# Reordering of the cross-block instruction schedule: where the next block's transposes, the previous block's layers 2 and 3, and the gram, move and pair stages sit among the layer-1 steps

A Trainium2 kernel in raw Bass, reviewed for correctness before it was run.

## The reference

~~~python
import numpy as np
import jax
import jax.numpy as jnp
def _softmax(x, axis=-1):
    return jax.nn.softmax(x, axis=axis)
def _gelu(x):
    return jax.nn.gelu(x, approximate=True)
def _silu(x):
    return jax.nn.silu(x)
def _sigmoid(x):
    return jax.nn.sigmoid(x)
def _layernorm(x, axis=-1, eps=1e-05):
    m = jnp.mean(x, axis=axis, keepdims=True)
    v = jnp.var(x, axis=axis, keepdims=True)
    return (x - m) / jnp.sqrt(v + eps)
def _scatter_add(tgt, idx, src, axis=0):
    return tgt.at[idx].add(src)
def _segment_sum(src, seg, n):
    return jax.ops.segment_sum(src, seg, n)
kernel_name = 'mk_rec_standalone_d1_rec_r8_79e6eb'
def setup_inputs(seed: int=0):
    np.random.seed(seed)
    _w = jnp.asarray
    def _rec_inputs():
        import jax
        import jax.numpy as jnp
        _rk = jax.random.key(seed)
        r_x = jax.random.randint(jax.random.fold_in(_rk, 1), (1024, 32), 0, 1000, jnp.int32)
        return r_x
    r_x = _rec_inputs()
    def _L0_rec_setup():
        import jax, jax.numpy as jnp
        import numpy as np
        F = 32
        V = 1000
        D = 64
        B = 1024
        P = F * (F - 1) // 2
        IN = F * D + P
        H1, H2, OUT = (1024, 512, 1000)
        key = jax.random.key(seed)
        ks = jax.random.split(key, 8)
        x = jax.random.randint(ks[0], (B, F), 0, V)
        emb_tables = jax.random.normal(ks[1], (F, V, D), dtype=jnp.float32) * 0.05
        W1 = jax.random.normal(ks[2], (IN, H1), dtype=jnp.float32) * (1.0 / np.sqrt(IN))
        b1 = jnp.zeros((H1,), dtype=jnp.float32)
        W2 = jax.random.normal(ks[3], (H1, H2), dtype=jnp.float32) * (1.0 / np.sqrt(H1))
        b2 = jnp.zeros((H2,), dtype=jnp.float32)
        W3 = jax.random.normal(ks[4], (H2, OUT), dtype=jnp.float32) * (1.0 / np.sqrt(H2))
        b3 = jnp.zeros((OUT,), dtype=jnp.float32)
        return {'x': x, 'emb_tables': emb_tables, 'W1': W1, 'b1': b1, 'W2': W2, 'b2': b2, 'W3': W3, 'b3': b3}
    _L0_rec_all = _L0_rec_setup()
    _L0_rec_in = {k: v for k, v in _L0_rec_all.items() if k in ('emb_tables', 'W1', 'b1', 'W2', 'b2', 'W3', 'b3')}
    del _L0_rec_all
    return {'r_x': r_x, 'L0_rec_emb_tables': _L0_rec_in['emb_tables'], 'L0_rec_W1': _L0_rec_in['W1'], 'L0_rec_b1': _L0_rec_in['b1'], 'L0_rec_W2': _L0_rec_in['W2'], 'L0_rec_b2': _L0_rec_in['b2'], 'L0_rec_W3': _L0_rec_in['W3'], 'L0_rec_b3': _L0_rec_in['b3']}
def reference(r_x, L0_rec_emb_tables, L0_rec_W1, L0_rec_b1, L0_rec_W2, L0_rec_b2, L0_rec_W3, L0_rec_b3):
    import jax
    import jax.numpy as jnp
    def _L0_rec_ref(x, emb_tables, W1, b1, W2, b2, W3, b3):
        import jax, jax.numpy as jnp
        import numpy as np
        F = 32
        V = 1000
        D = 64
        B = 1024
        P = F * (F - 1) // 2
        IN = F * D + P
        H1, H2, OUT = (1024, 512, 1000)
        e = emb_tables[jnp.arange(F)[None, :], x]
        gram = jnp.einsum('bid,bjd->bij', e, e)
        iu, ju = jnp.triu_indices(F, k=1)
        cross = gram[:, iu, ju]
        h = jnp.concatenate([e.reshape(B, F * D), cross], axis=1)
        h = jax.nn.relu(h @ W1 + b1)
        h = jax.nn.relu(h @ W2 + b2)
        logits = h @ W3 + b3
        return jax.nn.sigmoid(logits)
    y = _L0_rec_ref(r_x, L0_rec_emb_tables, L0_rec_W1, L0_rec_b1, L0_rec_W2, L0_rec_b2, L0_rec_W3, L0_rec_b3)
    return y
_drawn_inputs = setup_inputs
def setup_inputs(seed=0):
    import zlib
    import numpy as np
    out = dict(_drawn_inputs(seed))
    spreads = {'L0_rec_b1': (0.0, 0.384), 'L0_rec_b2': (0.0, 0.312), 'L0_rec_b3': (0.0, 0.1)}
    factors = {'L0_rec_emb_tables': 5.513, 'L0_rec_W1': 5.502}
    for name, (base, spread) in spreads.items():
        noise = np.random.default_rng([zlib.crc32(name.encode()), seed]).standard_normal(out[name].shape)
        drawn = base * np.exp(spread * noise) if base else spread * noise
        out[name] = jnp.asarray(drawn.astype(out[name].dtype))
    for name, factor in factors.items():
        out[name] = (out[name] * factor).astype(out[name].dtype)
    return out
~~~

## The kernel before

This version passed the check below.

~~~python
import concourse.bass as bass
from concourse import mybir
from contextlib import ExitStack
P = 128
B, F, V, D = 1024, 32, 1000, 64
H1, H2, OUT = 1024, 512, 1000
NB = 256
BLOCKS = B // NB
BT = NB // P
KT = F * D // P
KP = KT // 2
QB = NB // 4
GROUPS = QB // 16
CROSS = 4
GROW = F + F // 2
OT = 125
RAWS = 4
RING = 4
XRING = 16
AHEAD = 3
LOADS_AHEAD = 6
def schedule():
    def emb(n, first, last):
        for k in range(first, last):
            yield ("emb", n, k)
    def l2(n, k):
        yield ("l2", n, k)
        if k % 2 == 1:
            yield ("h2", n, k // 2)
    def l3(n, k):
        yield ("l3", n, k)
        yield ("out", n, k)
    yield ("tr", 0, 0)
    yield ("tr", 0, 1)
    for n in range(BLOCKS):
        if n == 0:
            for m in range(2, KP - 1):
                yield from emb(n, 2 * m - 4, 2 * m - 2)
                yield ("tr", n, m)
            yield from emb(n, 10, 11)
            yield ("tr", n, KP - 1)
            yield from emb(n, 11, 12)
        else:
            for k in range(4):
                yield from emb(n, k, k + 1)
                yield ("tr", n, k + 2)
                yield from l2(n - 1, k)
            yield from emb(n, 4, 5)
            yield ("tr", n, 6)
            yield from emb(n, 5, 6)
            yield ("tr", n, 7)
            yield from l3(n - 1, 0)
            yield from l3(n - 1, 1)
            yield from emb(n, 6, 8)
        yield ("gram", n)
        if n == 0:
            yield from emb(n, 12, 13)
        else:
            yield from emb(n, 8, 11)
        yield ("move", n)
        if n > 0:
            yield from l3(n - 1, 2)
            yield from emb(n, 11, 14)
        else:
            yield from emb(n, 13, 14)
        yield ("pairs", n)
        yield from emb(n, 14, 16)
        yield ("pair", n, 0)
        if n + 1 < BLOCKS:
            yield ("tr", n + 1, 0)
        yield ("pair", n, 1)
        yield ("pair", n, 2)
        if n + 1 < BLOCKS:
            yield ("tr", n + 1, 1)
        yield ("pair", n, 3)
        yield ("h1", n)
        if n > 0:
            yield from l3(n - 1, 3)
    for k in range(4):
        yield from l2(BLOCKS - 1, k)
    for k in range(4):
        yield from l3(BLOCKS - 1, k)
def recsys_kernel(nc, x, tables, w1, b1, w2, b2, w3, b3, ident_in, out):
    fp32, fp32r, i32 = mybir.dt.float32, mybir.dt.float32r, mybir.dt.int32
    ALU = mybir.AluOpType
    ACT = mybir.ActivationFunctionType
    ITEMS = list(schedule())
    STEPS = [item for item in ITEMS if item[0] in ("emb", "pair", "l2", "l3")]
    STEP = {item: u for u, item in enumerate(STEPS)}
    OUTS = [item for item in ITEMS if item[0] == "out"]
    def used_after(*item):
        return STEP[item] + 1
    def outs_before(item):
        return sum(ITEMS.index(o) < ITEMS.index(item) for o in OUTS)
    gd = nc.dram_tensor("gram_scratch", [4 * F, GROW, QB], fp32, kind="Internal").ap()
    ctx = ExitStack()
    with ctx:
        def sb(name, shape, dt):
            return ctx.enter_context(nc.sbuf_tensor(name, shape, dt))
        def pb(name, shape, dt):
            return ctx.enter_context(nc.psum_tensor(name, shape, dt))
        def sem(name):
            return ctx.enter_context(nc.semaphore(name))
        xi = sb("xi", [P, BLOCKS * BT, F], i32)
        offs = sb("offs", [P, BLOCKS * BT, F], i32)
        idx = sb("idx", [P, BLOCKS * BT, F], i32)
        ident = sb("ident", [P, P], fp32)
        b1s = sb("b1s", [P, H1 // P], fp32)
        b2s = sb("b2s", [P, H2 // P], fp32)
        b3s = sb("b3s", [OT, OUT // OT], fp32)
        warm = sb("warm", [OT, 1], fp32)
        gap = sb("gap", [P, 96], i32)
        emb = sb("emb", [P, 2, KT, BT, 2 * D], fp32)
        xhi = sb("xhi", [P, XRING, NB], fp32r)
        xlo = sb("xlo", [P, XRING, NB], fp32r)
        z = sb("z", [P, P // 4, 4, F], fp32)
        dg = sb("dg", [P, F, QB], fp32)
        gc = sb("gc", [P, 4, CROSS, QB], fp32)
        gchi = sb("gchi", [P, CROSS, NB], fp32r)
        gclo = sb("gclo", [P, CROSS, NB], fp32r)
        h1f = sb("h1f", [P, H1 // P, NB], fp32)
        h1hi = sb("h1hi", [P, H1 // P, NB], fp32r)
        h1lo = sb("h1lo", [P, H1 // P, NB], fp32r)
        h2f = sb("h2f", [P, H2 // P, NB], fp32)
        h2hi = sb("h2hi", [P, H2 // P, NB], fp32r)
        h2lo = sb("h2lo", [P, H2 // P, NB], fp32r)
        res = sb("res", [OT, 2, 2 * NB], fp32)
        wraw = sb("wraw", [P, RAWS, H1], fp32)
        whi = sb("whi", [P, RING, H1], fp32r)
        wlo = sb("wlo", [P, RING, H1], fp32r)
        h1p = pb("h1p", [P, 4, 512], fp32)
        misc = pb("misc", [P, 4, 512], fp32)
        l2p = misc[:, 2:4, :]
        s_const = sem("s_const")
        s_x = sem("s_x")
        s_offs = sem("s_offs")
        s_idx = sem("s_idx")
        s_gap = sem("s_gap")
        s_emb = [[sem(f"s_emb{i}_{m}") for m in range(KP)] for i in range(2)]
        s_raw = [sem(f"s_raw{r}") for r in range(RAWS)]
        s_whi = sem("s_whi")
        s_wlo = sem("s_wlo")
        s_used = sem("s_used")
        s_t = sem("s_t")
        s_xlo = sem("s_xlo")
        s_zeven = sem("s_zeven")
        s_zodd = sem("s_zodd")
        s_gram = sem("s_gram")
        s_dga = sem("s_dga")
        s_dgv = sem("s_dgv")
        s_gdw = sem("s_gdw")
        s_gc = sem("s_gc")
        s_gchi = sem("s_gchi")
        s_gclo = sem("s_gclo")
        s_h1f = sem("s_h1f")
        s_h1hi = sem("s_h1hi")
        s_h1lo = sem("s_h1lo")
        s_h2f = sem("s_h2f")
        s_h2hi = sem("s_h2hi")
        s_h2lo = sem("s_h2lo")
        s_sig = sem("s_sig")
        s_out = [sem(f"s_out{j}") for j in range(2)]
        block = ctx.enter_context(nc.Block())
        def width(kind):
            return OUT if kind == "l3" else H1
        def chunk_in_dram(kind, n, k):
            if kind == "emb":
                return w1[k]
            if kind == "pair":
                return w1[KT + k]
            return w2[k] if kind == "l2" else w3[k]
        def two_tiles(m):
            return slice(2 * m % XRING, 2 * m % XRING + 2)
        def transposed(m):
            return misc[:, m % 2, :].rearrange("p (k b) -> p k b", k=2)
        def by_quad(m, odd, t):
            half = transposed(m)[D * odd:D * (odd + 1), :, P * t:P * (t + 1)]
            return half.rearrange("d k (c q) -> d c q k", c=4)
        def z_of(m, odd, t):
            at = KT * odd + 2 * m
            return z[D * t:D * (t + 1), :, :, at:at + 2].rearrange("d q c k -> d c q k")
        def gram_diagonal(g, c):
            banks = misc[F * c:F * (c + 1), 2 * (g % 2):2 * (g % 2) + 2, :]
            return banks.rearrange("p t (q j) -> p j t q", q=8)[:, F * (c % 2):F * (c % 2 + 1), :, :]
        def dg_of(g, c):
            return dg[F * c:F * (c + 1), :, :].rearrange("p j (t q) -> p j t q", t=BT)[:, :, :, 8 * g:8 * g + 8]
        @block.sync
        def _(sp):
            def load(u):
                if u >= len(STEPS):
                    return
                kind, n, k = STEPS[u]
                if u >= RAWS:
                    sp.wait_ge(s_wlo, u - RAWS + 1)
                sp.dma_start(wraw[:, u % RAWS, 0:width(kind)],
                             chunk_in_dram(kind, n, k)).then_inc(s_raw[u % RAWS], 16)
            sp.dma_start(xi[:], x).then_inc(s_x, 16)
            load(0)
            sp.dma_start(ident[:], ident_in).then_inc(s_const, 16)
            sp.dma_start(b1s[:], b1).then_inc(s_const, 16)
            sp.dma_start(b2s[:], b2).then_inc(s_const, 16)
            sp.dma_start(b3s[:], b3).then_inc(s_const, 16)
            for u in range(1, LOADS_AHEAD):
                load(u)
            for kind, n, *k in ITEMS:
                if kind in ("emb", "pair", "l2", "l3"):
                    load(STEP[kind, n, k[0]] + LOADS_AHEAD)
                if kind == "gram":
                    if n > 0:
                        sp.wait_ge(s_gc, 64 * n)
                    sp.wait_ge(s_dga, GROUPS * (n + 1))
                    sp.wait_ge(s_dgv, GROUPS * (n + 1))
                    sp.dma_start(gd[:, 0:F, :], dg[:]).then_inc(s_gdw, 16)
                    sp.dma_start(gd[:, F:GROW, :], dg[:, 0:F // 2, :]).then_inc(s_gdw, 16)
                if kind == "move":
                    sp.wait_ge(s_gdw, 32 * (n + 1))
                    if n > 0:
                        sp.wait_ge(s_gclo, n)
                    for kk in range(4):
                        src = bass.AP(tensor=gd.tensor, offset=(CROSS * kk + 1) * QB,
                                      ap=[[(GROW + 1) * QB, F], [F * GROW * QB, 4], [1, CROSS * QB]])
                        sp.dma_start(gc[F * kk:F * (kk + 1), :, :, :].rearrange("i c s q -> i c (s q)"),
                                     src).then_inc(s_gc, 16)
                if kind == "out":
                    j = k[0]
                    sp.wait_ge(s_sig, 4 * n + j + 1)
                    sp.dma_start(out.rearrange("(s p) b -> p s b", p=OT)[:, 2 * j:2 * j + 2, n * NB:(n + 1) * NB],
                                 res[:, j % 2, :].rearrange("p (s b) -> p s b", s=2)).then_inc(s_out[j % 2], 16)
            for j in range(2):
                sp.wait_ge(s_out[j], 32 * BLOCKS)
        @block.gpsimd
        def _(pool):
            nc.gpsimd.iota(offs[:], [[0, BLOCKS * BT], [V, F]], base=0, channel_multiplier=0).then_inc(s_offs, 1)
            pool.wait_ge(s_idx, 1)
            gaps = 0
            for n in range(BLOCKS):
                if n == 1:
                    pool.wait_ge(s_idx, 2)
                for m in range(KP):
                    if n >= 2:
                        pool.wait_ge(s_t, KP * (n - 2) + m + 1)
                    for k in (2 * m, 2 * m + 1):
                        for t in range(BT):
                            for f in range(2):
                                nc.gpsimd.indirect_dma_start(
                                    emb[:, n % 2, k, t, f * D:(f + 1) * D], None, tables,
                                    bass.IndirectOffsetOnAxis(
                                        ap=idx[:, BT * n + t, 2 * k + f:2 * k + f + 1], axis=0),
                                ).then_inc(s_emb[n % 2][m], 16)
                                gaps += 1
                                nc.gpsimd.iota(gap[:], [[1, 96]], base=0,
                                               channel_multiplier=0).then_inc(s_gap, 1)
                                pool.wait_ge(s_gap, gaps)
        @block.scalar
        def _(act):
            act.wait_ge(s_const, 64)
            nc.scalar.activation(warm[:], b3s[:, 0:1], ACT.Sigmoid)
            def weight_hi(u):
                if u >= len(STEPS):
                    return
                w = width(STEPS[u][0])
                act.wait_ge(s_raw[u % RAWS], 16 * (u // RAWS + 1))
                if u >= RING:
                    act.wait_ge(s_used, u - RING + 1)
                nc.scalar.copy(whi[:, u % RING, 0:w], wraw[:, u % RAWS, 0:w]).then_inc(s_whi, 1)
            def transposed_hi(n, m):
                i = KP * n + m
                act.wait_ge(s_t, i + 1)
                nc.scalar.copy(xhi[:, two_tiles(m), :], transposed(m))
                for t in range(BT):
                    last = nc.scalar.copy(z_of(m, 0, t), by_quad(m, 0, t))
                last.then_inc(s_zeven, 1)
            def gram_copies(n):
                for g in range(GROUPS):
                    act.wait_ge(s_gram, GROUPS * n + g + 1)
                    for c in range(2):
                        last = nc.scalar.copy(dg_of(g, c), gram_diagonal(g, c))
                    last.then_inc(s_dga, 1)
            def pairs_hi(n):
                act.wait_ge(s_gc, 64 * (n + 1))
                if n > 0:
                    act.wait_ge(s_used, used_after("pair", n - 1, CROSS - 1))
                nc.scalar.copy(gchi[:].rearrange("p s (t c q) -> p (s t) c q", t=BT, c=4),
                               gc[:].rearrange("p c s (t q) -> p (s t) c q", t=BT)).then_inc(s_gchi, 1)
            def h1_out(n):
                act.wait_ge(s_used, used_after("pair", n, CROSS - 1))
                if n > 0:
                    act.wait_ge(s_h1lo, 4 * n)
                for j in range(H1 // P):
                    nc.scalar.activation(h1f[:, j, :], h1p[:, j // 2, NB * (j % 2):NB * (j % 2 + 1)], ACT.Relu,
                                         bias=b1s[:, j:j + 1]).then_inc(s_h1f, 1)
            def h2_out(n, bank):
                act.wait_ge(s_used, used_after("l2", n, 2 * bank + 1))
                if n > 0:
                    act.wait_ge(s_h2lo, 2 * n)
                for i in range(2):
                    j = 2 * bank + i
                    nc.scalar.activation(h2f[:, j, :], l2p[:, bank, NB * i:NB * (i + 1)], ACT.Relu,
                                         bias=b2s[:, j:j + 1]).then_inc(s_h2f, 1)
            def outputs(n, j):
                act.wait_ge(s_used, used_after("l3", n, j))
                if 2 * n + j // 2 > 0:
                    act.wait_ge(s_out[j % 2], 16 * (2 * n + j // 2))
                for i in range(2):
                    last = nc.scalar.activation(res[:, j % 2, NB * i:NB * (i + 1)],
                                                l2p[0:OT, j % 2, NB * i:NB * (i + 1)], ACT.Sigmoid,
                                                bias=b3s[:, 2 * j + i:2 * j + i + 1])
                last.then_inc(s_sig, 1)
            for u in range(AHEAD):
                weight_hi(u)
            for kind, n, *k in ITEMS:
                if kind in ("emb", "pair", "l2", "l3"):
                    weight_hi(STEP[kind, n, k[0]] + AHEAD)
                if kind == "tr":
                    transposed_hi(n, k[0])
                if kind == "gram":
                    if n > 0:
                        act.wait_ge(s_gdw, 32 * n)
                    gram_copies(n)
                if kind == "pairs":
                    pairs_hi(n)
                if kind == "h1":
                    h1_out(n)
                if kind == "h2":
                    h2_out(n, k[0])
                if kind == "out":
                    outputs(n, k[0])
        @block.vector
        def _(dve):
            dve.wait_ge(s_x, 16)
            dve.wait_ge(s_offs, 1)
            nc.vector.tensor_tensor(idx[:, 0:BT, :], xi[:, 0:BT, :], offs[:, 0:BT, :], ALU.add).then_inc(s_idx, 1)
            nc.vector.tensor_tensor(idx[:, BT:, :], xi[:, BT:, :], offs[:, BT:, :], ALU.add).then_inc(s_idx, 1)
            def weight_lo(u):
                if u >= len(STEPS):
                    return
                w = width(STEPS[u][0])
                dve.wait_ge(s_whi, u + 1)
                for i in range(4):
                    part = slice(w // 4 * i, w // 4 * (i + 1))
                    last = nc.vector.tensor_tensor(wlo[:, u % RING, part], wraw[:, u % RAWS, part],
                                                   whi[:, u % RING, part].bitcast(fp32), ALU.subtract)
                last.then_inc(s_wlo, 1)
            def transposed_lo(n, m):
                i = KP * n + m
                dve.wait_ge(s_zeven, i + 1)
                nc.vector.tensor_tensor(xlo[:, two_tiles(m), :], transposed(m),
                                        xhi[:, two_tiles(m), :].bitcast(fp32), ALU.subtract).then_inc(s_xlo, 1)
                for t in range(BT):
                    last = nc.vector.tensor_copy(z_of(m, 1, t), by_quad(m, 1, t))
                last.then_inc(s_zodd, 1)
            def gram_copies(n):
                for g in range(GROUPS):
                    dve.wait_ge(s_gram, GROUPS * n + g + 1)
                    for c in range(2, 4):
                        last = nc.vector.tensor_copy(dg_of(g, c), gram_diagonal(g, c))
                    last.then_inc(s_dgv, 1)
            def pairs_lo(n):
                dve.wait_ge(s_gchi, n + 1)
                nc.vector.tensor_tensor(gclo[:].rearrange("p s (t c q) -> p (s t) c q", t=BT, c=4),
                                        gc[:].rearrange("p c s (t q) -> p (s t) c q", t=BT),
                                        gchi[:].bitcast(fp32).rearrange("p s (t c q) -> p (s t) c q", t=BT, c=4),
                                        ALU.subtract).then_inc(s_gclo, 1)
            def split(full, hi, lo, j, full_at, hi_sem, hi_at, lo_sem):
                two = slice(2 * j, 2 * j + 2)
                dve.wait_ge(*full_at)
                nc.vector.tensor_copy(hi[:, two, :], full[:, two, :]).then_inc(hi_sem, 1)
                dve.wait_ge(hi_sem, hi_at)
                nc.vector.tensor_tensor(lo[:, two, :], full[:, two, :], hi[:, two, :].bitcast(fp32),
                                        ALU.subtract).then_inc(lo_sem, 1)
            def h1_split(n):
                if n > 0:
                    dve.wait_ge(s_used, used_after("l2", n - 1, 3))
                for j in range(4):
                    split(h1f, h1hi, h1lo, j, (s_h1f, 8 * n + 2 * j + 2), s_h1hi, 4 * n + j + 1, s_h1lo)
            def h2_split(n, j):
                if n > 0:
                    dve.wait_ge(s_used, used_after("l3", n - 1, 3))
                split(h2f, h2hi, h2lo, j, (s_h2f, 4 * n + 2 * j + 2), s_h2hi, 2 * n + j + 1, s_h2lo)
            for u in range(AHEAD):
                weight_lo(u)
            for kind, n, *k in ITEMS:
                if kind in ("emb", "pair", "l2", "l3"):
                    weight_lo(STEP[kind, n, k[0]] + AHEAD)
                if kind == "tr":
                    transposed_lo(n, k[0])
                if kind == "gram":
                    if n > 0:
                        dve.wait_ge(s_gdw, 32 * n)
                    gram_copies(n)
                if kind == "pairs":
                    pairs_lo(n)
                if kind == "h1":
                    h1_split(n)
                if kind == "h2":
                    h2_split(n, k[0])
        @block.tensor
        def _(pe):
            pe.wait_ge(s_const, 64)
            def three(dst, slot, cols, hi, lo, start, stop):
                nc.tensor.matmul(dst, whi[:, slot, cols], hi, start=start, stop=False, skip_group_check=True)
                nc.tensor.matmul(dst, whi[:, slot, cols], lo, start=False, stop=False, skip_group_check=True)
                return nc.tensor.matmul(dst, wlo[:, slot, cols], hi, start=False, stop=stop,
                                        skip_group_check=True)
            def transposes(n, m):
                i = KP * n + m
                pe.wait_ge(s_emb[n % 2][m], 128 * (n // 2 + 1))
                if i >= 2:
                    pe.wait_ge(s_zodd, i - 1)
                if n > 0 and m < 2:
                    pe.wait_ge(s_dga, GROUPS * n)
                    pe.wait_ge(s_dgv, GROUPS * n)
                for k in range(2):
                    for t in range(BT):
                        last = nc.tensor.transpose(misc[:, m % 2, NB * k + P * t:NB * k + P * (t + 1)],
                                                   emb[:, n % 2, 2 * m + k, t, :], ident[:])
                last.then_inc(s_t, 1)
            def gram(n):
                pe.wait_ge(s_zeven, KP * (n + 1))
                pe.wait_ge(s_zodd, KP * (n + 1))
                if n > 0:
                    pe.wait_ge(s_sig, outs_before(("gram", n)))
                for g in range(GROUPS):
                    if g >= 2:
                        pe.wait_ge(s_dga, GROUPS * n + g - 1)
                        pe.wait_ge(s_dgv, GROUPS * n + g - 1)
                    for q in range(8):
                        for h in range(2):
                            for t in range(BT):
                                zq = z[D * t:D * (t + 1), 8 * g + q, 2 * h:2 * h + 2, :].rearrange("d c f -> d (c f)")
                                last = nc.tensor.matmul(misc[D * h:D * (h + 1), 2 * (g % 2) + t, D * q:D * (q + 1)],
                                                        zq, zq, start=True, stop=True)
                    last.then_inc(s_gram, 1)
            def layer1(kind, n, k, slot):
                if kind == "emb":
                    pe.wait_ge(s_xlo, KP * n + k // 2 + 1)
                    hi, lo = xhi[:, k % XRING, :], xlo[:, k % XRING, :]
                else:
                    pe.wait_ge(s_gclo, n + 1)
                    hi, lo = gchi[:, k, :], gclo[:, k, :]
                first, final = (kind, k) == ("emb", 0), (kind, k) == ("pair", CROSS - 1)
                for j in range(H1 // P):
                    if first and n > 0 and j % 2 == 0:
                        pe.wait_ge(s_h1f, 8 * (n - 1) + j + 2)
                    last = three(h1p[:, j // 2, NB * (j % 2):NB * (j % 2 + 1)], slot,
                                 slice(P * j, P * (j + 1)), hi, lo, first and j % 2 == 0, final)
                return last
            def layer2(n, k, slot):
                bank, half = k // 2, k % 2
                if k == 0:
                    if n > 0:
                        pe.wait_ge(s_sig, 4 * n)
                    grams = GROUPS * (n + 1)
                    pe.wait_ge(s_dga, grams)
                    pe.wait_ge(s_dgv, grams)
                for c in range(4):
                    if bank == 0 and c % 2 == 0:
                        pe.wait_ge(s_h1lo, 4 * n + 2 * half + c // 2 + 1)
                    for i in range(2):
                        last = three(l2p[:, bank, NB * i:NB * (i + 1)], slot,
                                     slice(2 * P * c + P * i, 2 * P * c + P * (i + 1)),
                                     h1hi[:, 4 * half + c, :], h1lo[:, 4 * half + c, :],
                                     (half, c, i) == (0, 0, 0), (half, c) == (1, 3))
                return last
            def layer3(n, k, slot):
                if k == 0:
                    pe.wait_ge(s_h2lo, 2 * n + 1)
                if k >= 2:
                    pe.wait_ge(s_sig, 4 * n + k - 1)
                    if n + 1 < BLOCKS:
                        pe.wait_ge(s_dga, GROUPS * (n + 2))
                        pe.wait_ge(s_dgv, GROUPS * (n + 2))
                for c in range(H2 // P):
                    if (k, c) == (0, 2):
                        pe.wait_ge(s_h2lo, 2 * n + 2)
                    for i in range(2):
                        last = three(l2p[0:OT, k % 2, NB * i:NB * (i + 1)], slot,
                                     slice(2 * OT * c + OT * i, 2 * OT * c + OT * (i + 1)),
                                     h2hi[:, c, :], h2lo[:, c, :], (c, i) == (0, 0), c == 3)
                return last
            for kind, n, *k in ITEMS:
                if kind == "tr":
                    transposes(n, k[0])
                if kind == "gram":
                    gram(n)
                if kind in ("emb", "pair", "l2", "l3"):
                    u = STEP[kind, n, k[0]]
                    pe.wait_ge(s_wlo, u + 1)
                    if kind in ("emb", "pair"):
                        last = layer1(kind, n, k[0], u % RING)
                    elif kind == "l2":
                        last = layer2(n, k[0], u % RING)
                    else:
                        last = layer3(n, k[0], u % RING)
                    last.then_inc(s_used, 1)
def pair_rows():
    import numpy as np
    rows = np.full((CROSS, P), -1)
    for t in range(CROSS):
        for kk in range(4):
            shift = CROSS * kk + t + 1
            for i in range(F if shift < F // 2 else F // 2):
                a, b = sorted(2 * (j % KT) + j // KT for j in (i, (i + shift) % F))
                rows[t, F * kk + i] = F * D + a * F - a * (a + 1) // 2 + b - a - 1
    return rows
def kernel(r_x, L0_rec_emb_tables, L0_rec_W1, L0_rec_b1, L0_rec_W2, L0_rec_b2, L0_rec_W3, L0_rec_b3):
    import numpy as np
    import concourse.bacc as bacc
    from concourse import mybir as mb
    from concourse.bass_utils import run_bass_kernel_spmd
    w1_in = np.asarray(L0_rec_W1)
    rows = pair_rows()
    w_pair = np.zeros((CROSS * P, H1), w1_in.dtype)
    w_pair[rows.ravel() >= 0] = w1_in[rows[rows >= 0]]
    w1 = np.concatenate([w1_in[:F * D], w_pair]).reshape(KT + CROSS, P, H1)
    w2 = np.asarray(L0_rec_W2).reshape(2, 4, P, 2, 2 * P).transpose(3, 0, 2, 1, 4).reshape(4, P, 8 * P)
    w3 = np.asarray(L0_rec_W3).reshape(4, P, 4, 2 * OT).transpose(2, 1, 0, 3).reshape(4, P, 8 * OT)
    arrays = {
        "x": np.asarray(r_x).reshape(BLOCKS * BT, P, F).transpose(1, 0, 2),
        "tables": np.asarray(L0_rec_emb_tables).reshape(F * V, D),
        "w1": w1,
        "b1": np.asarray(L0_rec_b1).reshape(H1 // P, P).T,
        "w2": w2,
        "b2": np.asarray(L0_rec_b2).reshape(H2 // P, P).T,
        "w3": w3,
        "b3": np.asarray(L0_rec_b3).reshape(OUT // OT, OT).T,
        "ident": np.eye(P, dtype=np.float32),
    }
    nc = bacc.Bacc("TRN2", target_bir_lowering=False, num_devices=1)
    args = [nc.dram_tensor(k + "_dram", v.shape, mb.dt.from_np(v.dtype), kind="ExternalInput").ap()
            for k, v in arrays.items()]
    out = nc.dram_tensor("out_dram", (OUT, B), mb.dt.float32, kind="ExternalOutput").ap()
    recsys_kernel(nc, *args, out)
    r = run_bass_kernel_spmd(nc, [{k + "_dram": np.ascontiguousarray(v) for k, v in arrays.items()}], core_ids=[0])
    return np.ascontiguousarray(np.asarray(r.results[0]["out_dram"]).T)
~~~

## The change

The change rewrites the generator `schedule()` that all engines but Pool walk. Each block's second and third layers are spread evenly between the next block's transposes and layer-1 steps, so the tensor engine always has ready matmuls while ScalarE and VectorE empty the transposes. The gram stage moves to just after step 12, and the remaining layer-1 steps cover the DRAM round trip of the pair products. The next block's first transpose moves to the end of the block, which takes the transposes out of the run of pair steps.

~~~diff
--- before.py
+++ after.py
@@ -29,54 +29,43 @@
             yield ("h2", n, k // 2)
     def l3(n, k):
         yield ("l3", n, k)
         yield ("out", n, k)
+    def steps_with_previous(n):
+        yield ("tr", n, 1)
+        yield from emb(n, 0, 2)
+        yield from l2(n - 1, 0)
+        for m in range(2, KP):
+            yield ("tr", n, m)
+            yield from (l2(n - 1, m - 1) if m <= 4 else l3(n - 1, m - 5))
+            yield from emb(n, 2 * m - 2, 2 * m if m < KP - 1 else 2 * m - 1)
     yield ("tr", 0, 0)
-    yield ("tr", 0, 1)
     for n in range(BLOCKS):
         if n == 0:
-            for m in range(2, KP - 1):
-                yield from emb(n, 2 * m - 4, 2 * m - 2)
+            for m in range(1, KP - 2):
+                yield from emb(n, 2 * m - 2, 2 * m)
                 yield ("tr", n, m)
             yield from emb(n, 10, 11)
-            yield ("tr", n, KP - 1)
+            yield ("tr", n, 6)
             yield from emb(n, 11, 12)
-        else:
-            for k in range(4):
-                yield from emb(n, k, k + 1)
-                yield ("tr", n, k + 2)
-                yield from l2(n - 1, k)
-            yield from emb(n, 4, 5)
-            yield ("tr", n, 6)
-            yield from emb(n, 5, 6)
             yield ("tr", n, 7)
-            yield from l3(n - 1, 0)
-            yield from l3(n - 1, 1)
-            yield from emb(n, 6, 8)
-        yield ("gram", n)
-        if n == 0:
             yield from emb(n, 12, 13)
         else:
-            yield from emb(n, 8, 11)
+            yield from steps_with_previous(n)
+        yield ("gram", n)
+        yield from emb(n, 13, 15)
         yield ("move", n)
-        if n > 0:
-            yield from l3(n - 1, 2)
-            yield from emb(n, 11, 14)
-        else:
-            yield from emb(n, 13, 14)
+        yield from emb(n, 15, 16)
         yield ("pairs", n)
-        yield from emb(n, 14, 16)
         yield ("pair", n, 0)
-        if n + 1 < BLOCKS:
-            yield ("tr", n + 1, 0)
         yield ("pair", n, 1)
         yield ("pair", n, 2)
-        if n + 1 < BLOCKS:
-            yield ("tr", n + 1, 1)
         yield ("pair", n, 3)
         yield ("h1", n)
         if n > 0:
             yield from l3(n - 1, 3)
+        if n + 1 < BLOCKS:
+            yield ("tr", n + 1, 0)
     for k in range(4):
         yield from l2(BLOCKS - 1, k)
     for k in range(4):
         yield from l3(BLOCKS - 1, k)
~~~

## The check

The check is the build for the chip, then a run in the instruction-level simulator with its race detector on. The run must end, and the outputs must be finite and agree with the reference within bounds. The ways it can end:

A. it passes
B. a data race: two accesses to the same memory (SBUF, PSUM or DRAM) that nothing orders, a PSUM bank conflict among them
C. a semaphore race: a wait that different increments can meet, or an increment or clear that is not ordered with a wait and can change what the wait sees
D. deadlock or hang: instructions wait on each other for ever, whether the build finds the cycle, the simulator stops, or the run times out
E. NaN or inf turns up in an output or on the way
F. wrong values: finite, but they differ from the reference by more than the check allows
G. a read of memory that was never written or still holds another tile's data, or an access out of bounds
H. the build refuses the kernel: no space, an operand or instruction that the hardware rules do not allow, or a check of the builder such as low-precision accumulation
I. the chip stops the program with an error

## The review, before the run

Only `schedule()` changes. The waits inside the engine programs are unchanged, so each wait must be checked against the new order. `GROUPS` is 4, `KP` is 8 and `BLOCKS` is 4.

**New order.** Block 0 runs tr 0, emb 0-1, tr 1, and so on to tr 7, emb 12, gram, emb 13-14, move, emb 15, pairs, pair 0-3, h1, tr(1,0). Block 1 then runs tr 1, emb 0-1, l2(0,0), tr 2, l2(0,1), h2(0,0), emb 2-3. It continues through tr 5, l3(0,0), tr 6, l3(0,1), tr 7, l3(0,2), emb 12, and only then gram(1).

**Checked and found safe**
- Layer-1 inputs: `s_xlo, KP * n + k // 2 + 1` always names a transpose already issued. Emb 12 and 13 need tr 6, and emb 14 and 15 need tr 7.
- `xhi`, `xlo` and `z` reuse: tr(n+1,0) follows every emb, pair and gram matmul of block n on PE. ScalarE waits on `s_t`, and VectorE waits on `s_zeven`.
- `misc` banks 0 and 1: `s_zodd, i - 1` guards alternate transposes. For m < 2, `s_dga` and `s_dgv` at `GROUPS * n` guard the handover from the previous gram, which is earlier in program order.
- Bank 2 passes from h2 to l3 under `s_h2lo >= 1`, and bank 3 under `s_h2lo >= 2`. Layer 2 waits for `GROUPS * (n + 1)` copies of its own block, which are earlier.
- `h1p`: emb(1,0) waits on `s_h1f` bank by bank before it starts a new group.
- Weight ring: block 0 has steps 0-19, and block 1 puts l2(0,0) at 22, l3(0,0) at 32, l3(0,1) at 35 and l3(0,2) at 38. `weight_hi(u)` needs `s_used >= u - 3`, and at look-ahead 3 that step is always earlier on PE. Loads run 6 ahead and need `s_wlo >= u - 3`, which holds up to l3(0,2).
- Pool: blocks 2 and 3 wait on `s_t` up to 16, which tr(1,7) supplies.
- Shapes, dtypes and numerics are untouched.

**Least trusted place: `layer3` with k = 2.** The code says:

`if k >= 2:` … `if n + 1 < BLOCKS: pe.wait_ge(s_dga, GROUPS * (n + 2))`, and the same for `s_dgv`.

This wait was written for an order in which l3(n-1,2) follows gram(n) and reuses a bank that gram(n) filled. Now `steps_with_previous` yields, at m = 7, `l3(n - 1, m - 5)`, which is l3(n-1,2). `yield ("gram", n)` comes only after that generator ends.

For the first occurrence, l3(0,2) has n = 0 and requires `s_dga >= 8` and `s_dgv >= 8`. Gram(0) has produced 4 of each. The other 4 come from `gram_copies(1)`, each waiting on `s_gram` from PE's gram(1). PE runs in program order and gram(1) lies behind l3(0,2), so PE waits on work it has not yet issued.

The other engines follow:
- ScalarE reaches out(0,2) and waits for `s_used >= 39`, which is l3(0,2) itself. It never reaches `gram_copies(1)`.
- VectorE stops at `weight_lo(42)` on `s_whi >= 43`.
- SP stops at out(0,2) on `s_sig >= 3`.
- Pool finishes its gathers.

No other code increments `s_dga` or `s_dgv`, so nothing can release the cycle.

The `s_sig` part of that wait is satisfiable: l3(0,2) needs 1, and outputs(0,0) runs earlier. The gram wait on `outs_before` adapts itself to the new order. The `s_dga`/`s_dgv` wait has its count fixed in `layer3` and does not adapt.

No unordered access was found before the stop, so a race report first is unlikely.

A 1%, B 2%, C 1%, D 94%, E 0%, F 1%, G 0%, H 1%, I 0%.

Forecast: D

## The result

The version deadlocked.

~~~text
DeadlockException: Deadlock detected!
simulate(): machine quiescent with 9 timeline(s) still parked — deadlock:
  core 0 I-157: parked on SemWait { wait: SyncWait { sync_type: semaphore, id: 145, ant_name: Some("s_sig"), wait_mode: sem_ge_imm, wait_value: Some(3), wait_reg: None }, receive_overhead_ns: 0 }
  core 0 I-1880: parked on SemWait { wait: SyncWait { sync_type: semaphore, id: 127, ant_name: Some("s_used"), wait_mode: sem_ge_imm, wait_value: Some(39), wait_reg: None }, receive_overhead_ns: 4 }
  core 0 I-2630: parked on SemWait { wait: SyncWait { sync_type: semaphore, id: 125, ant_name: Some("s_whi"), wait_mode: sem_ge_imm, wait_value: Some(43), wait_reg: None }, receive_overhead_ns: 7 }
  core 0 I-2631: parked on DeviceAcquire { device: Engine { engine: DVE, component: WAIT_STAGE }, role: OTHER, parts: DeviceParts { mask: 65535, mode: 0 } }
  core 0 I-2632: parked on DeviceAcquire { device: Engine { engine: DVE, component: WAIT_STAGE }, role: OTHER, parts: DeviceParts { mask: 65535, mode: 0 } }
  core 0 I-2633: parked on DeviceAcquire { device: Engine { engine: DVE, component: WAIT_STAGE }, role: OTHER, parts: DeviceParts { mask: 65535, mode: 0 } }
  core 0 I-2635: parked on DeviceAcquire { device: Engine { engine: DVE, component: WAIT_STAGE }, role: OTHER, parts: DeviceParts { mask: 65535, mode: 0 } }
  core 0 I-4401: parked on SemWait { wait: SyncWait { sync_type: semaphore, id: 133, ant_name: Some("s_dga"), wait_mode: sem_ge_imm, wait_value: Some(8), wait_reg: None }, receive_overhead_ns: 12 }
  core 0 I-6874: parked on SemWait { wait: SyncWait { sync_type: semaphore, id: 96, ant_name: Some("barrier_Pool_Activation_PE_DVE_SP_gather"), wait_mode: sem_ge_imm, wait_value: Some(4), wait_reg: None }, receive_overhead_ns: 8 }
  Core 0: ACT waits for PE, PE waits for ACT.
  Core 0: ACT is stuck at I-1880 (EventSemaphore, just before kernel.py:294): s_used (Sem127) is 38 and must be >= 39. PE I-4425 (Matmult, kernel.py:392) would add 1, but comes 24 instructions after I-4401, where PE is stuck; 73 more instructions would add to it.
  Core 0: PE is stuck at I-4401 (EventSemaphore, just before kernel.py:390): s_dga (Sem133) is 4 and must be >= 8. ACT I-1889 (TensorCopy, kernel.py:266) would add 1, but comes 7 instructions after I-1880, where ACT is stuck; 11 more instructions would add to it.
  Core 0: DVE is stuck at I-2630 (TensorTensor, kernel.py:330): s_whi (Sem125) is 42 and must be >= 43. ACT I-1885 (TensorCopy, kernel.py:254) would add 1, but comes 4 instructions after I-1880, where ACT is stuck; 69 more instructions would add to it.
[cut]
~~~

## The repair

A later version passed the same check. Against the failing version:

~~~diff
--- before.py
+++ after.py
@@ -79,6 +79,8 @@
     OUTS = [item for item in ITEMS if item[0] == "out"]
     def used_after(*item):
         return STEP[item] + 1
+    def grams_before(*item):
+        return sum(o[0] == "gram" for o in ITEMS[:ITEMS.index(item)])
     def outs_before(item):
         return sum(ITEMS.index(o) < ITEMS.index(item) for o in OUTS)
     gd = nc.dram_tensor("gram_scratch", [4 * F, GROW, QB], fp32, kind="Internal").ap()
@@ -439,9 +441,8 @@
                 if k == 0:
                     if n > 0:
                         pe.wait_ge(s_sig, 4 * n)
-                    grams = GROUPS * (n + 1)
-                    pe.wait_ge(s_dga, grams)
-                    pe.wait_ge(s_dgv, grams)
+                    pe.wait_ge(s_dga, GROUPS * grams_before("l2", n, k))
+                    pe.wait_ge(s_dgv, GROUPS * grams_before("l2", n, k))
                 for c in range(4):
                     if bank == 0 and c % 2 == 0:
                         pe.wait_ge(s_h1lo, 4 * n + 2 * half + c // 2 + 1)
@@ -456,9 +457,8 @@
                     pe.wait_ge(s_h2lo, 2 * n + 1)
                 if k >= 2:
                     pe.wait_ge(s_sig, 4 * n + k - 1)
-                    if n + 1 < BLOCKS:
-                        pe.wait_ge(s_dga, GROUPS * (n + 2))
-                        pe.wait_ge(s_dgv, GROUPS * (n + 2))
+                    pe.wait_ge(s_dga, GROUPS * grams_before("l3", n, k))
+                    pe.wait_ge(s_dgv, GROUPS * grams_before("l3", n, k))
                 for c in range(H2 // P):
                     if (k, c) == (0, 2):
                         pe.wait_ge(s_h2lo, 2 * n + 2)
~~~

## Which parts matter

Each of these was run through the same check:

- only the part of the repair at lines 82 to 82 (from `def outs_before(item):`) of the failing version: deadlocked, as before
- the repair without its part at lines 442 to 444 (from `grams = GROUPS * (n + 1)`) of the failing version: passed the check
- the repair without its part at lines 459 to 461 (from `if n + 1 < BLOCKS:`) of the failing version: deadlocked, as before

## Why

**The fault.** `layer3` asks for a fixed number of gram copies that fitted the old order of `schedule()` and no longer fits the new one. For `k >= 2` it says `if n + 1 < BLOCKS:` and then `pe.wait_ge(s_dga, GROUPS * (n + 2))`, with the same count for `s_dgv`. That count includes the copies of gram(n+1).

In the old order l3(n-1,2) came after gram(n), so those copies came before it in the list. In the new order `steps_with_previous(n)` reaches m = 7 and yields `l3(n - 1, m - 5)`, which is l3(n-1,2). `yield ("gram", n)` follows only when that generator has ended.

**The order of events.** In the item list the first such place reads l3(0,2), out(0,2), emb(1,12), gram(1). Block 0 holds steps 0 to 19, and counting through block 1 makes l3(0,2) step 38.

- PE, the waiter, stands at l3(0,2). It wants 4 * 2 = 8 on `s_dga`, but gram(0) gave only 4. The tool says "s_dga (Sem133) is 4 and must be >= 8".
- ScalarE holds the next `s_dga` increments in `gram_copies(1)`, later in the list. Before them it stands at out(0,2), where `used_after("l3", 0, 2)` is 39. The tool says "s_used (Sem127) is 38 and must be >= 39".
- The increment ScalarE needs hangs on the last matmul of l3(0,2). The step has 4 * 2 * 3 = 24 matmuls, which agrees with "comes 24 instructions after I-4401".

So PE waits for ScalarE and ScalarE waits for PE. Passing out(0,2) would not free ScalarE either. `gram_copies(1)` waits on `s_gram`, which PE raises in gram(1), behind its own blocked wait.

VectorE stops at `weight_lo(42)`, issued at emb(1,12), step 39, and needs `s_whi` 43. SP stops at out(0,2) on `s_sig` 3. Both stops follow from the cycle. PE's `s_dgv` wait, next in the code, has the same fault: it needs VectorE's `gram_copies(1)`, which also waits on `s_gram` from gram(1).

**The repair.** `grams_before` counts the gram items that precede an item in `ITEMS`, and `layer3` multiplies that by `GROUPS`. For l3(0,2) the wait becomes 4, already met. For l3(0,3), which follows gram(1), it stays 8.

This is a cure and not a silencing. Odd gram groups write `misc` banks 2 and 3, which are the banks of `l2p`, so layer 3 must wait for the copies of every gram already issued, and it still does (for k = 0 and 1 through the wait at l2(n,0), with no gram in between). The opposite direction is held by gram's own `pe.wait_ge(s_sig, outs_before(("gram", n)))`, which for gram(1) is now 3 and covers out(0,2). The repaired version passed with the race detector on.

**What the runs of parts decide.**
- The helper alone deadlocks, because nothing calls it.
- The repair without the `layer3` lines deadlocks.
- The repair without the `layer2` lines passes. At l2(n,0) exactly n + 1 grams precede in either form, so the value is unchanged and those lines have nothing to do with the fault.

The helper and the `layer3` lines are therefore sufficient together. The helper is needed because those lines call it.

**Not settled.** The run stopped at l3(0,2). By the same count l3(1,2) would ask for 12 with 8 available, and l3(2,2) for 16 with 12 available; not run. Moving gram(n) back in front of l3(n-1,2) should also satisfy this wait; not run.

## On a chip

A chip would hang too: the engines run separate instruction streams that meet only through semaphores, and no instruction able to run would raise `s_dga` above 4. The Trainium skill, "Debugging Trainium Hangs", names unsatisfiable semaphore waits as a cause of kernel hangs and describes the execution timeout that ends them. No chip run is shown.

## The review in hindsight

The review named the right letter and the right lines. The deciding step was to set the target of the `layer3` wait, `GROUPS * (n + 2)`, against the new position of gram: "Gram(0) has produced 4 of each. The other 4 come from `gram_copies(1)`". It then followed the missing increments back to PE's own gram(1), behind the waiting step.

Counting steps made the forecast checkable. The predicted stops at `s_used >= 39`, `s_whi >= 43` and `s_sig >= 3` all appear in the tool text with those values.

It also set the fixed count against `outs_before`, which is computed from the item list. The repair generalises the same idea with `grams_before`. No real flaw shows against the printed result.

## What to carry to other kernels

When a change reorders a list that several engines walk, go through every wait whose target is written as a formula of the block number and recount how many producers now stand before it. A target that was exact in the old order can name an increment that depends on work the waiting engine issues only later, and the cycle then closes. Targets counted from the list itself follow a reorder, as `outs_before` did here and `grams_before` does in the repair. Lower such a wait only to the work already issued, and check that the opposite direction on the shared bank is still ordered.
